# A change to a kernel

A Trainium2 kernel in raw Bass. Each change is traced through the code before it is run; then its result is given, and at the end why.

## The inputs

From the reference program:

~~~python
kernel_name = 'mk_conv_preact_d2_conv_nhwc64_81653b'
_drawn_inputs = setup_inputs
def setup_inputs(seed: int = 0):
    np.random.seed(seed)
    _w = jnp.asarray
    def _rec_inputs():
        import jax
        import jax.numpy as jnp
        _gk = jax.random.key(seed)
        x = -0.000125 + 0.9999 * jax.random.normal(jax.random.fold_in(_gk, 1), (8, 256, 256, 64), jnp.float32)
        return x
    x = _rec_inputs()
    def _L0_conv_setup():
        import jax, jax.numpy as jnp
        import numpy as np
        B, H, W, C = (8, 256, 256, 64)
        M1, M2 = (32, 32)
        SCALE = 1.0 / (C * C)
        def _compl_mul2d(inp, weights):
            return jnp.einsum('bxyi,ioxy->bxyo', inp, weights)
        key = jax.random.key(seed)
        ku, k1, k2, k3, k4 = jax.random.split(key, 5)
        u = jax.random.normal(ku, (B, H, W, C), dtype=jnp.float32)
        wshape = (C, C, M1, M2)
        w_pos_r = SCALE * jax.random.normal(k1, wshape, dtype=jnp.float32)
        w_pos_i = SCALE * jax.random.normal(k2, wshape, dtype=jnp.float32)
        w_neg_r = SCALE * jax.random.normal(k3, wshape, dtype=jnp.float32)
        w_neg_i = SCALE * jax.random.normal(k4, wshape, dtype=jnp.float32)
        return {'u': u, 'w_pos_r': w_pos_r, 'w_pos_i': w_pos_i, 'w_neg_r': w_neg_r, 'w_neg_i': w_neg_i}
    _L0_conv_all = _L0_conv_setup()
    _L0_conv_in = {k: v for k, v in _L0_conv_all.items() if k in ('w_pos_r', 'w_pos_i', 'w_neg_r', 'w_neg_i', )}
    del _L0_conv_all
    def _L1_conv_setup():
        import jax, jax.numpy as jnp
        import numpy as np
        from jax import lax
        N, H, W, C_IN = (16, 112, 112, 64)
        C_OUT, KSIZE, STRIDE, PAD = (64, 3, 1, 1)
        key = jax.random.key(seed)
        kx, kw = jax.random.split(key)
        x = jax.random.normal(kx, (N, H, W, C_IN), dtype=jnp.float32)
        fan_in = KSIZE * KSIZE * C_IN
        fan_out = KSIZE * KSIZE * C_OUT
        std = np.sqrt(2.0 / (fan_in + fan_out)).astype(np.float32)
        kernels = jax.random.normal(kw, (C_OUT, KSIZE, KSIZE, C_IN), dtype=jnp.float32) * std
        return {'x': x, 'kernels': kernels, 'mode': 0}
    _L1_conv_all = _L1_conv_setup()
    _L1_conv_in = {k: v for k, v in _L1_conv_all.items() if k in ('kernels', )}
    del _L1_conv_all
    return {
        "x": x,
        "L0_conv_w_pos_r": _L0_conv_in["w_pos_r"],
        "L0_conv_w_pos_i": _L0_conv_in["w_pos_i"],
        "L0_conv_w_neg_r": _L0_conv_in["w_neg_r"],
        "L0_conv_w_neg_i": _L0_conv_in["w_neg_i"],
        "L1_conv_kernels": _L1_conv_in["kernels"],
    }
def setup_inputs(seed=0):
    import zlib
    import numpy as np
    out = dict(_drawn_inputs(seed))
    spreads = {}
    factors = {'L0_conv_w_pos_r': 64.0,
     'L0_conv_w_pos_i': 64.0,
     'L0_conv_w_neg_r': 64.0,
     'L0_conv_w_neg_i': 64.0}
    for name, (base, spread) in spreads.items():
        noise = np.random.default_rng([zlib.crc32(name.encode()), seed]).standard_normal(out[name].shape)
        drawn = base * np.exp(spread * noise) if base else spread * noise
        out[name] = jnp.asarray(drawn.astype(out[name].dtype))
    for name, factor in factors.items():
        out[name] = (out[name] * factor).astype(out[name].dtype)
    return out
~~~

## The kernel

This version passes the check below. Parts that the changes do not touch are left out, as marked.

~~~python
import numpy as np
import concourse.bass as bass
from concourse import mybir
from contextlib import ExitStack
F32 = mybir.dt.float32
F32R = mybir.dt.float32r
F16 = mybir.dt.float16
ALU = mybir.AluOpType
ACT = mybir.ActivationFunctionType
AX = mybir.AxisListType
P = 128
B, H, W, C = 8, 256, 256, 64
NKX, NKY = 64, 32
NPIX = H * W
GRP = 2
NORM = float(GRP * NPIX)
EPS = 1e-5
RC = 16
CPI = H // RC
NCH = B * CPI
GIVEN = 1
KC = 4
MC = KC * NKY
WSCALE = 8192.0
CW = {}
# ... lines 26 to 30 left out
NCONST = _at
def constants():
    cst = np.zeros((P, NCONST), np.float64)
    def put(name, a):
        cst[:, CW[name][0]:CW[name][1]] = np.asarray(a).reshape(P, -1)
# ... lines 36 to 63 left out
class Chain:
    def __init__(self, eng, sem, before, steps):
        self.eng, self.sem, self.before, self.steps, self.n = eng, sem, before, steps, 0
    def __call__(self, ins):
        self.n += 1
        ins.then_inc(self.sem, 1)
        self.eng.wait_ge(self.sem, self.before + self.n)
    def end(self):
        assert self.n == self.steps, self.n
def program(nc, x, w_pos_r, w_pos_i, w_neg_r, w_neg_i, ker, cst_in, out):
    modes_x = nc.dram_tensor("modes_x", [B, P, NKX * NKY], F32, kind="Internal").ap()
    modes_o = nc.dram_tensor("modes_o", [3, B, NKX, NKY * C], F32, kind="Internal").ap()
    with ExitStack() as ctx:
        sb = lambda name, shape, dt=F32: ctx.enter_context(nc.sbuf_tensor(name, shape, dt))
        sem = lambda name: ctx.enter_context(nc.semaphore(name))
        ps = ctx.enter_context(nc.psum_tensor("ps", [P, 8, 512], F32))
# ... lines 80 to 91 left out
        with ExitStack() as ctx_am:
            room = ctx_am.enter_context(nc.sbuf_tensor("room", [P, 2 * C * MC], F32))
            w_first = [ctx_am.enter_context(nc.semaphore(f"w_in{u}")) for u in range(2)]
# ... lines 95 to 97 left out
def setup(nc, cst_in, ker, ps, cst, con, ones, halves, taps, w_sq, fi_hi, fi_lo):
    with ExitStack() as ctx:
        kw = ctx.enter_context(nc.sbuf_tensor("kw", [C, 9, 2, C], F32))
        w_part = ctx.enter_context(nc.sbuf_tensor("w_part", [P, 1], F32))
        w_junk = ctx.enter_context(nc.sbuf_tensor("w_junk", [P, 3 * 4 * C], F32))
        raw = ctx.enter_context(nc.sbuf_tensor("raw_taps", [P, 3, 4 * C], F32))
        sem = lambda name: ctx.enter_context(nc.semaphore(name))
# ... lines 105 to 108 left out
        def _(sync):
            sync.dma_start(cst[:, :], cst_in).then_inc(consts_in, 16)
            for r in range(2):
                sync.dma_start(kw[:, :, r, :], ker.rearrange("o y x i -> o (y x) i")).then_inc(kernels_in, 16)
        @block.tensor
        def _(pe):
            pe.wait_ge(consts_in, 16)
            pe.wait_ge(kernels_in, 32)
            ident64 = con("ident")[0:C, 0:C]
            for tap in range(9):
                last = nc.tensor.transpose(ps[:, tap // 8, (tap % 8) * C:(tap % 8 + 1) * C],
                                           kw[:, tap, :, :].rearrange("o r i -> o (r i)"), ident64)
            last.then_inc(turned, 1)
            pe.wait_ge(squared, 1)
            pe.wait_ge(filled, 2)
            nc.tensor.matmul(ps[:, 2, 0:1], halves[:, :], w_part[:, :], start=True, stop=True).then_inc(summed, 1)
        @block.vector
        def _(dve):
# ... lines 127 to 143 left out
            nc.vector.tensor_copy(part(0), raw[:, 0, :])
            nc.vector.tensor_copy(part(1), raw[:, 2, :]).then_inc(squared, 1)
            dve.wait_ge(squared, 2)
            nc.vector.tensor_tensor(raw[:, 0, :], raw[:, 0, :], raw[:, 2, :], ALU.add).then_inc(filled, 1)
# ... lines 148 to 158 left out
def weight_chunks(w_pair):
    return [w.rearrange("i o (m k) y -> m i o (k y)", k=KC) for w in w_pair]
def phase_a(nc, x, w_pos, modes_x, ps, con, con_in, ident, ones, mean0, dev0, room, w_first):
    NX = 8
    CB = 4
    CG = 16
    KB = 8
    NTR, NHG, NKB = C // CB, C // CG, NKY // KB
    FIRST = (0, 3)
    POOL_ADDS = (6, 9, 12, 15)
    DVE_ADDS = tuple(n for n in range(CPI) if n not in FIRST + POOL_ADDS)
    NDA, NPA = len(DVE_ADDS), len(POOL_ADDS)
    HDFT_AT = (1, 3, 6, 9)
    TURN_AT = (10, 11, 12, 13)
    SUMS_AT = 15
    RED_AT = 1
    x_v = x.rearrange("b (n r) (p j) c -> (b n) p r (j c)", r=RC, j=2)
    with ExitStack() as ctx:
        sb = lambda name, shape, dt=F32: ctx.enter_context(nc.sbuf_tensor(name, shape, dt))
        sem = lambda name: ctx.enter_context(nc.semaphore(name))
# ... lines 179 to 199 left out
        STATS = 6
# ... lines 201 to 204 left out
            def load(n, u):
                for half in (slice(0, RC // 2), slice(RC // 2, RC)):
                    sync.dma_start(xt[:, u, half, :], x_v[n][:, half]).then_inc(x_in[u], 16)
# ... lines 208 to 222 left out
        def _(pe):
            def over_h(b, q):
                pe.wait_ge(gh_even, b * (NTR // 2) + NTR // 2)
                pe.wait_ge(gh_odd, b * (NTR // 2) + NTR // 2)
                pe.wait_ge(xh_evac, b * NHG + (q + 1))
                pe.wait_ge(xc_ready, b + GIVEN)
                for n, (g, f) in enumerate(((0, 0), (0, 1), (1, 0), (1, 1))):
                    lo = 64 * g + 32 * f
                    last = nc.tensor.matmul(ps[:, 6 + q % 2, :], fh[:, g, f, :],
                                            gh[:, CG * q:CG * (q + 1), lo:lo + NKY], start=(n == 0), stop=(n == 3))
                last.then_inc(hdft_done, 1)
            def turn_modes(b, q):
                pe.wait_ge(xh_evac, b * NHG + (NHG + 2))
                pe.wait_ge(xc_evac, b * NKB + (q + 1))
                for i in range(KB // 2):
                    ky = KB * q + 2 * i
                    last = nc.tensor.transpose(ps[:, 2 + q % 2, i * P:(i + 1) * P],
                                               xh[:, ky:ky + 2, :].rearrange("p y c -> p (y c)"), ident)
                last.then_inc(mode_turned, 1)
            def sums(b):
                pe.wait_ge(xc_evac, b * NKB + (NKB + 2))
                pe.wait_ge(red_ready, b + 1 + GIVEN)
                nc.tensor.matmul(ps[:, 6, 0:1], red4[:, :, :, :].rearrange("p a g e -> p (a g e)"),
                                 ones[:, 0:1], start=True, stop=True)
                nc.tensor.matmul(ps[:, 6, 1:2], con("pair_re"), xc[:, 0, 0:1],
                                 start=True, stop=True).then_inc(sums_done, 1)
            def rest(b, n):
                if n in HDFT_AT:
                    over_h(b, HDFT_AT.index(n))
                if n in TURN_AT:
                    turn_modes(b, TURN_AT.index(n))
                if n == SUMS_AT:
                    sums(b)
            def image(b, first=False):
                for n in range(CPI):
                    pe.wait_ge(x_in[n % NX], (b * (CPI // NX) + n // NX) * 32 + 32)
                    pe.wait_ge(dft_evac, b * CPI + (n + 1))
                    for j in range(2):
                        for g in range(2):
                            last = nc.tensor.matmul(ps[64 * g:64 * g + 64, n % 2, :], fw[:, j, :],
                                                    xt[:, n % NX, 8 * g:8 * g + 8, C * j:C * j + C],
                                                    start=(j == 0), stop=(j == 1))
                    last.then_inc(dft_done, 1)
                    if not first:
                        rest(b - 1, n)
                pe.wait_ge(dft_evac, b * CPI + (CPI + 2))
                for q in range(NTR):
                    if q >= 4:
                        pe.wait_ge((gh_even, gh_odd)[q % 2], b * (NTR // 2) + ((q - 4) // 2 + 1))
                    for i in range(CB):
                        last = nc.tensor.transpose(ps[:, 2 + q % 4, i * P:(i + 1) * P], gw[:, CB * q + i, :], ident)
                    last.then_inc(turned, 1)
# ... lines 275 to 280 left out
        def _(act):
            def take_modes(b, q):
                if q == 0:
                    act.wait_ge(xc_stored, b * 16 + 16)
                act.wait_ge(mode_turned, b * NKB + (q + 1) + GIVEN)
                bank = ps[:, 2 + q % 2, :].rearrange("p (y f k) -> p f k y", y=KB // 2, f=2)
                for f in range(2):
                    for e in range(2):
                        last = nc.scalar.activation(xc[C * f:C * f + C, :, KB * q + e:KB * (q + 1):2],
                                                    bank[C * e:C * e + C, f, :, :], ACT.Copy)
                last.then_inc(xc_evac, 1)
            def image(b, first=False):
                for n in range(CPI):
                    act.wait_ge(x_in[n % NX], (b * (CPI // NX) + n // NX) * 32 + 32)
                    if n in FIRST:
                        act.wait_ge(acc_summed[FIRST.index(n)], b + GIVEN)
                        to = acc[:, FIRST.index(n), :]
                    elif n in POOL_ADDS:
                        act.wait_ge(sq_pool_added, b * NPA + POOL_ADDS.index(n) + GIVEN)
                        to = sq[:, 2, :]
                    else:
                        k = DVE_ADDS.index(n)
                        act.wait_ge(sq_added, b * NDA + max(k - 1, 0) + GIVEN)
                        to = sq[:, k % 2, :]
                    nc.scalar.activation(to, xt[:, n % NX, :, :].rearrange("p r e -> p (r e)"),
                                         ACT.Square).then_inc(sq_done, 1)
                    if not first and n - 1 in TURN_AT:
                        take_modes(b - 1, TURN_AT.index(n - 1))
                act.wait_ge(hdft_done, b * NHG + GIVEN)
                for q in range(0, NTR, 2):
                    act.wait_ge(turned, b * NTR + (q + 1) + GIVEN)
                    nc.scalar.activation(gh[:, CB * q:CB * (q + 1), :].rearrange("p c k -> p (c k)"),
                                         ps[:, 2 + q % 4, :], ACT.Copy).then_inc(gh_even, 1)
# ... lines 314 to 320 left out
            def add(b, n):
                if n in DVE_ADDS:
                    k = DVE_ADDS.index(n)
                    dve.wait_ge(sq_done, b * CPI + (n + 1))
                    dve.wait_ge(sq_added, b * NDA + k + GIVEN)
                    nc.vector.tensor_tensor(acc[:, 0, :], acc[:, 0, :], sq[:, k % 2, :], ALU.add).then_inc(sq_added, 1)
            def reduce(b, i):
                if i == 0:
                    dve.wait_ge(sq_added, b * NDA + NDA + GIVEN)
                    dve.wait_ge(red_ready, b + GIVEN)
                else:
                    dve.wait_ge(sq_pool_added, b * NPA + NPA + GIVEN)
                nc.vector.tensor_reduce(red[:, i, :], acc[:, i, :].rearrange("p (m g e) -> p g m e", g=C // GRP, e=GRP),
                                        AX.XY, ALU.add).then_inc(acc_summed[i], 1)
            def group(b):
                for i in range(2):
                    dve.wait_ge(acc_summed[i], b + 1 + GIVEN)
                dve.wait_ge(sums_done, b + GIVEN)
                for a in range(2):
                    part = lambda i: red[:, i, :].unsqueeze(2).broadcast_to([P, C // GRP, GRP])
                    last = nc.vector.tensor_tensor(red4[:, a, :, :], part(0), part(1), ALU.add)
                last.then_inc(red_ready, 1)
            def take_h(b, q):
                if q == 0:
                    dve.wait_ge(mode_turned, b * NKB + GIVEN)
                dve.wait_ge(hdft_done, b * NHG + (q + 1) + GIVEN)
                nc.vector.tensor_copy(xh[:, :, CG * q:CG * (q + 1)],
                                      ps[:, 6 + q % 2, :].rearrange("p (c y) -> p y c", c=CG)).then_inc(xh_evac, 1)
# ... lines 349 to 359 left out
            def rest(b, n):
                if n == RED_AT:
                    reduce(b, 1)
                    group(b)
                if n - 1 in HDFT_AT:
                    take_h(b, HDFT_AT.index(n - 1))
            def image(b, first=False):
                dve.wait_ge(turned, b * NTR + GIVEN)
                for n in range(CPI):
                    dve.wait_ge(dft_done, b * CPI + (n + 1))
                    nc.vector.tensor_copy(gw[:, :, 8 * n:8 * n + 8],
                                          ps[:, n % 2, :].rearrange("p (r c) -> p c r", c=C)).then_inc(dft_evac, 1)
                    if 1 <= n < CPI - 1:
                        add(b, n - 1)
                    if not first:
                        rest(b - 1, n)
                dve.wait_ge(hdft_done, b * NHG + GIVEN)
                for q in range(1, NTR, 2):
                    dve.wait_ge(turned, b * NTR + (q + 1) + GIVEN)
                    nc.vector.tensor_copy(gh[:, CB * q:CB * (q + 1), :].rearrange("p c k -> p (c k)"),
                                          ps[:, 2 + q % 4, :]).then_inc(gh_odd, 1)
                add(b, CPI - 2)
                if not first:
                    stats(b - 1)
                reduce(b, 0)
# ... lines 385 to 397 left out
            def adds(b):
                for k, n in enumerate(POOL_ADDS):
                    pool.wait_ge(sq_done, b * CPI + (n + 1))
                    pool.wait_ge(sq_pool_added, b * NPA + k + GIVEN)
                    nc.gpsimd.tensor_tensor(acc[:, 1, :], acc[:, 1, :], sq[:, 2, :], ALU.add).then_inc(sq_pool_added, 1)
            def store(b):
                pool.wait_ge(xc_ready, b + 1 + GIVEN)
                pool.dma_start(modes_x[b], xc[:, :, :].rearrange("p k y -> p (k y)")).then_inc(xc_stored, 16)
# ... lines 406 to 412 left out
def phase_m(nc, w_pos, w_neg, modes_x, modes_o, ps, con, con_in, dev0, room, w_first):
    NM = NKX // KC
    NW = 4
    TQ = 4
    KT = NKY // TQ
    with ExitStack() as ctx:
        sb = lambda name, shape, dt=F32: ctx.enter_context(nc.sbuf_tensor(name, shape, dt))
        sem = lambda name: ctx.enter_context(nc.semaphore(name))
# ... lines 421 to 437 left out
        HALF = NM // 2
        @block.sync
        def _(sync):
            def load_w(sign, m_half, u):
                for ri in range(2):
                    sync.dma_start(wt(u)[C * ri:C * ri + C, :, :], w_v[sign][ri][m_half]).then_inc(w_in[u], 16)
            def load_x(m, u):
                sync.dma_start(xs[:, u, :, :], xs_v[m]).then_inc(xs_in[u], 16)
            def multiplied(n):
                sync.wait_ge(o_done, n * KC + (KC + GIVEN))
# ... lines 448 to 524 left out
def phase_b(nc, x, out, modes_x, modes_o, ps, con, con_in, ident, ones, halves, taps, w_sq, mean0, dev0, fi_hi, fi_lo):
    RB = 8
    NB = H // RB
    BB = 4
    NIT = NB // BB
    OB = 2
    NY = H // 4
    RING = 16
    ZW = W + 2
    PH = P
    PARTS = (2, 3, 0, 1)
    NP = len(PARTS)
    NV = NP - 1
    NOT = NKY // 8
    NTB = C // 4
    NF = 3
    Y0, S0, CV = 0, 2, 4
    x_v = x.rearrange("b (n r) (p j) c -> b n p j r c", r=RC, j=2)
    out_v = out.rearrange("b (n r) (p j) c -> b n p r (j c)", r=RB, j=2)
    with ExitStack() as ctx:
        sb = lambda name, shape, dt=F32: ctx.enter_context(nc.sbuf_tensor(name, shape, dt))
        sem = lambda name: ctx.enter_context(nc.semaphore(name))
# ... lines 547 to 555 left out
        zh = sb("b_zh", [P, RING, NP, PH], F16)
        zl = sb("b_zl", [P, RING, NP, PH], F16)
        wh = sb("b_wh", [P, NP, 4, C], F16)
        wl = sb("b_wl", [P, NP, 4, C], F16)
        next_wh = sb("b_next_wh", [P, NP, 4, C], F16)
        next_wl = sb("b_next_wl", [P, NP, 4, C], F16)
        wc = sb("b_wc", [P, 2, C])
        m1 = sb("b_m1", [P, RB * C])
        diag = sb("b_diag", [P, C])
        seed = sb("b_seed", [1, OB, 8])
        mrow = sb("b_mrow", [P, C])
        next_mrow = sb("b_next_mrow", [P, C])
        ob = sb("b_ob", [P, OB, RB, 2 * C])
        col = {n: sc[:, i:i + 1] for i, n in enumerate(
            ("a_rest", "a_ky0", "a_mirror", "a_dc", "part", "dc", "mean", "mean_d", "var", "sd", "sigma", "rstd",
             "w1", "w2", "fro", "froot", "f", "inv_f", "sigma_f", "neg_inv_f", "next_rstd", "next_inv_f", "next_neg_inv_f"))}
        om_in, xm_in = sem("om_in"), sem("xm_in")
        x_in = [sem(f"bx_in{u}") for u in range(2)]
        oc_turned, oc_evac = sem("oc_turned"), sem("oc_evac")
        part_ready, group_done, var_ready, sd_ready = map(sem, ("part_ready", "group_done", "b_var_ready", "sd_ready"))
        sig_done, fro_ready, froot_ready = map(sem, ("sig_done", "fro_ready", "froot_ready"))
        mean_ready, mrow_done, om_fixed, next_ready = map(sem, ("mean_ready", "mrow_done", "om_fixed", "next_ready"))
        f_ready, next_wh_ready = sem("f_ready"), sem("next_wh_ready")
        rstd_ready, scale_ready, wh_ready, wl_ready = map(sem, ("rstd_ready", "scale_ready", "wh_ready", "wl_ready"))
        t_done, t_hi, t_lo, ts_ready = map(sem, ("t_done", "t_hi", "t_lo", "ts_ready"))
        y_done, y_evac, v_sum, v_diff = map(sem, ("y_done", "y_evac", "v_sum", "v_diff"))
        m1_evac, m1_ready = sem("m1_evac"), sem("m1_ready")
        z_hi, z_lo, conv_done, out_evac = map(sem, ("z_hi", "z_lo", "conv_done", "out_evac"))
        out_stored = [sem(f"out_stored{u}") for u in range(OB)]
        bstep, cleared = sem("bstep"), sem("cleared")
        block = ctx.enter_context(nc.Block())
        YG = 8
        YE = 2
        SLOT = 4
        CG = NP + 1
        STEPS = 36
        y_order = lambda last: [[n for n in (2 * kk + 3, 2 * kk + 4) if not (last and n >= 2 * BB)] for kk in range(BB)]
        t_banks_of = lambda bn: 6 if isinstance(bn, int) and bn == 0 else 2
        T_AT = {(kk, i): [5 * kk + i + 1] for kk in range(BB - 1) for i in range(-1, NP)}
        T_AT[BB - 2, NP - 1].append(NTB - 1)
        @block.sync
        def _(sync):
            def load_x(b, n, u):
                for j in range(2):
                    sync.dma_start(xt[:, u, j, :, :], x_v[b, n][:, j]).then_inc(x_in[u], 16)
            def body(b, it, last=False, more=True):
                for kk in range(BB):
                    if kk % 2 == 0 and not (last and not more):
                        sync.wait_ge(y_done, b * NY + it * (2 * BB) + (2 * kk + 4 + YG))
                        if last:
                            load_x(b + 1, kk // 2, kk // 2)
                        else:
                            load_x(b, it * 2 + (kk // 2 + 2), kk // 2)
                    sync.wait_ge(out_evac, b * (NV * NB) + it * (NV * BB) + NV * (kk + 1) + NV)
                    sync.dma_start(out_v[b, it * BB + kk], ob[:, kk % OB, :, :]).then_inc(out_stored[kk % OB], 16)
            def image(b, more=True):
                with sync.Fori(0, NIT - 1) as it:
                    body(b, it)
                body(b, NIT - 1, last=True, more=more)
# ... lines 615 to 625 left out
        def _(pe):
            def turn_modes(bn, q):
                if q == 0:
                    pe.wait_ge(om_in, bn * 64 + 64)
                    pe.wait_ge(t_lo, bn * NTB + GIVEN)
                if q >= 2:
                    pe.wait_ge(oc_evac, bn * NOT + (q - 1))
                for i in range(4):
                    ky = 8 * q + 2 * i
                    last = nc.tensor.transpose(ps[:, S0 + q % 2, i * P:(i + 1) * P],
                                               om[:, 0, ky:ky + 2, :].rearrange("p y c -> p (y c)"), ident)
                last.then_inc(oc_turned, 1)
            def group_sums(bn):
                pe.wait_ge(part_ready, bn + 1 + GIVEN)
                nc.tensor.matmul(ps[:, S0, 0:1], con("pair_all"), col["part"], start=True, stop=True)
                nc.tensor.matmul(ps[:, S0, 1:2], con("pair_re"), col["dc"], start=True, stop=True).then_inc(group_done, 1)
            def norm_sums(bn):
                pe.wait_ge(var_ready, bn + 1)
                nc.tensor.matmul(ps[:, S0, 2:3], halves[:, :], col["var"], start=True, stop=True).then_inc(sig_done, 1)
                pe.wait_ge(mean_ready, bn + 1)
                nc.tensor.matmul(ps[:, S0 + 1, 0:C], ones[:, :], diag[:, :], start=True, stop=True).then_inc(mrow_done, 1)
            def t_bank(bn, q):
                if q == 0:
                    pe.wait_ge(om_fixed, bn + 1)
                    pe.wait_ge(fro_ready, bn + 1)
                if q >= t_banks_of(bn):
                    pe.wait_ge(t_lo, bn * NTB + (q - t_banks_of(bn) + 1) + GIVEN)
                for i in range(2):
                    for half in range(2):
                        c = 2 * q + i + half * (C // 2)
                        last = nc.tensor.matmul(ps[64 * half:64 * half + 64, S0 + q % t_banks_of(bn), i * H:(i + 1) * H],
                                                om[:, :, :, c].rearrange("p f y -> p (f y)"), con("eh"),
                                                start=True, stop=True)
                last.then_inc(t_done, 1)
            def y_bank(b, it, n):
                u = (n // 4) % 2
                if n % 4 == 0:
                    pe.wait_ge(x_in[u], b * (CPI // 2 * 32) + it * 32 + (n // 8 * 32 + 32))
                pe.wait_ge(ts_ready, b * NB + it * BB + (n // 2 + 1) + GIVEN)
                pe.wait_ge(y_evac, b * NY + it * (2 * BB) + (n + 1))
                bank = Y0 + n % 2
                for k in range(2):
                    r = (n % 4) * 4 + 2 * k
                    for jj in range(2):
                        j = 1 - jj
                        nc.tensor.matmul(ps[:, bank, k * W + jj * P:k * W + (jj + 1) * P],
                                         xt[:, u, j, r:r + 2, :].rearrange("p r c -> p (r c)"), ident, is_transpose=True,
                                         start=(k == 0 and jj == 0), stop=False, skip_group_check=True)
                for k in range(2):
                    r = (n % 2) * 4 + 2 * k
                    for f in (fi_hi, fi_lo):
                        last = nc.tensor.matmul(ps[:, bank, k * W:(k + 1) * W],
                                                ts[:, (n // 2) % 4, r:r + 2, :].rearrange("p r c -> p (r c)"), f[:, :],
                                                start=False, stop=(f is fi_lo and k == 1), skip_group_check=True)
                last.then_inc(y_done, 1)
            def product(b, it, kk, i, first_block, last_block):
                blocks = b * NB + it * BB + kk
                if i == 0:
                    pe.wait_ge(z_lo, b * NY + it * (2 * BB) + (2 * kk + (2 if last_block else 3)) + SLOT)
                    if first_block:
                        pe.wait_ge(wh_ready, b + 1)
                        pe.wait_ge(wl_ready, b + 1)
                    pe.wait_ge(m1_evac, blocks + GIVEN)
                else:
                    pe.wait_ge(out_evac, blocks * NV + i)
                pairs = range(4 * kk - (0 if first_block else 1), 4 * kk + (4 if last_block else 5))
                pairs = sorted(pairs, key=lambda q: not 4 * kk <= q < 4 * kk + 4)
                part = PARTS[i]
                n, total = 0, 3 * len(pairs)
                for z, w in ((zh, wh), (zl, wh), (zh, wl)):
                    for pair in pairs:
                        row = 2 * pair - 1 - RB * kk
                        q0, q1 = max(0, -row), min(4, RB - row)
                        last = nc.tensor.matmul(
                            ps[:, CV + i, (row + q0) * C:(row + q1) * C],
                            z[:, pair % RING, part, :],
                            w[:, part, q0:q1, :].rearrange("p q o -> p (q o)"),
                            start=(n == 0), stop=(n == total - 1), skip_group_check=True)
                        n += 1
                last.then_inc(conv_done, 1)
            def body(b, it, number=None, more=True):
                last = number == NIT - 1
                for kk, banks in enumerate(y_order(last)):
                    for n in banks:
                        y_bank(b, it, n)
                    at = (number, kk) if more else None
                    for i in range(-1, NP):
                        if i >= 0:
                            product(b, it, kk, i, number == 0 and kk == 0, last and kk == BB - 1)
                        if i == 1:
                            if at in ((0, 2), (0, 3)):
                                turn_modes(b + 1, 2 * kk - 4)
                                turn_modes(b + 1, 2 * kk - 3)
                            if at == (2, 0):
                                group_sums(b + 1)
                            if at == (2, 1):
                                norm_sums(b + 1)
                        if last and more:
                            for q in T_AT.get((kk, i), ()):
                                t_bank(b + 1, q)
                            if kk == BB - 1:
                                for n in {1: (0, 1), 2: (2,)}.get(i, ()):
                                    y_bank(b + 1, 0, n)
            def image(b, more=True):
                body(b, 0, 0, more)
                body(b, 1, 1, more)
                body(b, 2, 2, more)
                with pe.Fori(3, NIT - 1) as it:
                    body(b, it)
                body(b, NIT - 1, NIT - 1, more)
            for q in range(NOT):
                turn_modes(0, q)
            group_sums(0)
            norm_sums(0)
            for q in range(NTB):
                t_bank(0, q)
            for n in range(NF):
                y_bank(0, 0, n)
            with pe.Fori(0, B - 1) as b:
                image(b)
            image(B - 1, more=False)
        def z_slot(t, n):
            return t[:, (2 * n) % RING:(2 * n) % RING + 2, :, :].rearrange("p k v e -> p (k v e)")
        def v_slot(n):
            return vb[:, n % 4, :, :, :].rearrange("p k v e -> p (k v e)")
        @block.scalar
        def _(act):
            def load_om(bn):
                act.wait_ge(t_done, bn * NTB + GIVEN)
                for form in range(2):
                    for ri in range(2):
                        act.dma_start(om[NKX * ri:NKX * ri + NKX, form, :, :].rearrange("p y o -> p (y o)"),
                                      modes_o[form + ri, bn]).then_inc(om_in, 16)
            def load_xm(bn):
                act.wait_ge(part_ready, bn + GIVEN)
                act.dma_start(xm[:, :, :].rearrange("p k y -> p (k y)"), modes_x[bn]).then_inc(xm_in, 16)
            def take_modes(bn, q):
                if q == 0:
                    act.wait_ge(part_ready, bn + GIVEN)
                act.wait_ge(oc_turned, bn * NOT + (q + 1))
                bank = ps[:, S0 + q % 2, :].rearrange("p (y f k) -> p f k y", y=4, f=2)
                for f in range(2):
                    last = nc.scalar.activation(oc[C * f:C * f + C, :, 8 * q:8 * q + 8:2], bank[0:C, f, :, :], ACT.Copy)
                for f in range(2):
                    last = nc.scalar.activation(oc[C * f:C * f + C, :, 8 * q + 1:8 * q + 8:2], bank[C:P, f, :, :], ACT.Copy)
                last.then_inc(oc_evac, 1)
            def roots(bn):
                act.wait_ge(var_ready, bn + 1)
                nc.scalar.activation(col["sd"], col["var"], ACT.Sqrt).then_inc(sd_ready, 1)
                act.wait_ge(fro_ready, bn + 1)
                nc.scalar.activation(col["froot"], col["fro"], ACT.Sqrt).then_inc(froot_ready, 1)
            def high_weights(bn):
                act.wait_ge(f_ready, bn + 1)
                if not isinstance(bn, int):
                    act.wait_ge(wh_ready, bn)
                nc.scalar.activation(next_wh[:, :, :, :], taps[:, :, :, :], ACT.Copy, scale=col["f"]).then_inc(next_wh_ready, 1)
            def t_high(bn, q):
# ... lines 783 to 791 left out
                last.then_inc(t_hi, 1)
            def rows(b, it, m):
                act.wait_ge(y_done, b * NY + it * (2 * BB) + (2 * m + 2))
                nc.scalar.activation(ts[:, m % 4, :, :], th[:, bass.ds(it * (BB * RB) + m * RB, RB), :].bitcast(F32), ACT.Copy)\
                    .then_inc(ts_ready, 1)
            def first_rows(bn, m):
                if m == 0:
                    act.wait_ge(t_lo, bn * NTB + NTB + GIVEN)
                rows(bn, 0, m)
            def take_y(b, it, n):
                act.wait_ge(y_done, b * NY + it * (2 * BB) + (n + 1 + YG))
                for s in (v_sum, v_diff):
                    act.wait_ge(s, b * NY + it * (2 * BB) + (n - 1 + SLOT))
                nc.scalar.activation(yb[:, n % 2, :, 1:1 + W], ps[:, Y0 + n % 2, :].rearrange("p (k w) -> p k w", k=2),
                                     ACT.Copy, scale=col["rstd"]).then_inc(y_evac, 1)
            def high(b, it, n, blocks):
                for s in (v_sum, v_diff):
                    act.wait_ge(s, b * NY + it * (2 * BB) + (n + 1 + SLOT))
                act.wait_ge(conv_done, blocks * NP + CG)
                nc.scalar.activation(z_slot(zh, n), v_slot(n), ACT.Copy).then_inc(z_hi, 1)
            def take_m1(b, it, kk):
                act.wait_ge(conv_done, b * (NP * NB) + it * (NP * BB) + (NP * kk + 1) + CG)
                act.wait_ge(out_evac, b * (NV * NB) + it * (NV * BB) + NV * kk + 1)
                nc.scalar.activation(m1[:, :], ps[:, CV, :], ACT.Copy, scale=col["inv_f"]).then_inc(m1_evac, 1)
            def low_weights(b):
                act.wait_ge(next_ready, b + 1)
                act.wait_ge(conv_done, b * (NP * NB) + CG)
                nc.scalar.activation(wl[:, :, :, :], next_wl[:, :, :, :], ACT.Copy).then_inc(wl_ready, 1)
            def body(b, it, number=None, more=True):
                last = number == NIT - 1
                for kk, banks in enumerate(y_order(last)):
                    t_banks = lambda i: T_AT.get((kk, i), ()) if last and more else ()
                    blocks = b * NB + it * BB + (kk - 1)
                    if number == 0 and kk == 0:
                        low_weights(b)
                    if not (last and kk + 3 >= BB):
                        rows(b, it, kk + 3)
                    for n in banks:
                        take_y(b, it, n)
                    for q in t_banks(-1):
                        t_high(b + 1, q)
                    if number == 0 and kk == 0:
                        act.wait_ge(scale_ready, b + 1)
                    take_m1(b, it, kk)
                    for n in banks[:1]:
                        high(b, it, n, blocks)
                    for q in t_banks(0):
                        t_high(b + 1, q)
                    for n in banks[1:]:
                        high(b, it, n, blocks)
                    for i in range(1, NP):
                        for q in t_banks(i):
                            t_high(b + 1, q)
                    if last and more and kk == BB - 1:
                        first_rows(b + 1, 0)
                        act.wait_ge(rstd_ready, b + 2)
                        take_y(b + 1, 0, 0)
                        first_rows(b + 1, 1)
                        take_y(b + 1, 0, 1)
                        high(b + 1, 0, 0, blocks - 1)
                        take_y(b + 1, 0, 2)
                        high(b + 1, 0, 1, blocks - 1)
                        first_rows(b + 1, 2)
                        high(b + 1, 0, 2, blocks - 1)
                    at = (number, kk) if more else None
                    if at == (0, 0):
                        load_om(b + 1)
                    if at == (0, 1):
                        load_xm(b + 1)
                    if at in ((0, 2), (0, 3)):
                        take_modes(b + 1, 2 * kk - 4)
                        take_modes(b + 1, 2 * kk - 3)
                    if at == (2, 2):
                        roots(b + 1)
                    if at == (NIT - 1, 0):
                        high_weights(b + 1)
            def image(b, more=True):
                body(b, 0, 0, more)
                body(b, 1, 1, more)
                body(b, 2, 2, more)
                with act.Fori(3, NIT - 1) as it:
                    body(b, it)
                body(b, NIT - 1, NIT - 1, more)
# ... lines 875 to 893 left out
        def _(dve):
            v = nc.vector
            def terms_rest(bn, step):
                dve.wait_ge(oc_evac, bn * NOT + NOT)
                dve.wait_ge(xm_in, bn * 16 + 16)
                step(v.tensor_tensor(col["dc"], oc[:, 0, 0:1], xm[:, 0, 0:1], ALU.add))
                step(v.scalar_tensor_tensor(xm[:, :, 1:], xm[:, :, 1:], 2.0, oc[:, :, 1:], ALU.mult, ALU.add))
            def sum_rest(bn, step):
                step(v.scalar_tensor_tensor(xm[:, :, 1:], xm[:, :, 1:], 1.0, oc[:, :, 1:], ALU.mult, ALU.mult,
                                            accum_out=col["a_rest"]))
# ... lines 904 to 913 left out
                step(v.scalar_tensor_tensor(col["part"], col["a_rest"], 2.0, col["w2"], ALU.mult, ALU.add))
                v.memset(sc[:, 47:48], 0.0).then_inc(part_ready, 1)
            def moments(bn, step):
                dve.wait_ge(group_done, bn + 1)
                step(v.tensor_scalar(col["mean_d"], ps[:, S0, 1:2], 1.0 / NORM, None, ALU.mult))
                step(v.tensor_tensor(col["mean"], col["mean_d"], mean0[:, bass.ds(bn, 1)], ALU.add))
                step(v.scalar_tensor_tensor(col["w1"], ps[:, S0, 0:1], 1.0 / NPIX, dev0[:, bass.ds(bn, 1)], ALU.mult, ALU.add))
                step(v.tensor_tensor(col["w2"], col["mean_d"], col["mean_d"], ALU.mult))
                step(v.scalar_tensor_tensor(col["w1"], col["w1"], 1.0 / NORM, col["w2"], ALU.mult, ALU.subtract))
                step(v.tensor_scalar(col["var"], col["w1"], 0.0, EPS, ALU.max, ALU.add))
                v.tensor_scalar(diag[:, :], con("diag_top"), col["mean"], None, ALU.mult).then_inc(mean_ready, 1)
                v.memset(sc[:, 47:48], 0.0).then_inc(var_ready, 1)
            def fix_modes(bn, step):
                dve.wait_ge(mrow_done, bn + 1)
                dve.wait_ge(bstep, step.before + step.n)
                step(v.tensor_copy(next_mrow[:, :], ps[:, S0 + 1, 0:C]))
                step(v.scalar_tensor_tensor(om[0:1, 0, 0, :], next_mrow[0:1, :], float(-NPIX), om[0:1, 0, 0, :], ALU.mult, ALU.add))
# ... lines 931 to 950 left out
            def weights(bn, step):
                if not isinstance(bn, int):
                    dve.wait_ge(wl_ready, bn)
                flat = lambda t: t[:, :, :, :].rearrange("p a q o -> p (a q o)")
                dve.wait_ge(next_wh_ready, bn + 1)
                step(v.scalar_tensor_tensor(flat(next_wl), flat(taps), col["f"], flat(next_wh), ALU.mult, ALU.subtract))
# ... lines 957 to 973 left out
            def t_low(bn, q):
                dve.wait_ge(t_hi, bn * NTB + (q + 1))
                for half in range(2):
                    c = 2 * q + half * (C // 2)
                    mine, other = slice(64 * half, 64 * half + 64), slice(64 * (1 - half), 64 * (1 - half) + 64)
                    last = v.tensor_tensor(th[other, :, c:c + 2],
                                           ps[mine, S0 + q % t_banks_of(bn), :].rearrange("p (c h) -> p h c", c=2),
                                           th[mine, :, c:c + 2].bitcast(F32), ALU.subtract)
                last.then_inc(t_lo, 1)
            def switch_rstd(bn):
                dve.wait_ge(next_ready, bn + 1)
                dve.wait_ge(y_evac, bn * NY + YE)
                v.tensor_copy(col["rstd"], col["next_rstd"]).then_inc(rstd_ready, 1)
            def switch_weights(b):
                dve.wait_ge(next_ready, b + 1)
                dve.wait_ge(conv_done, b * (NP * NB) + CG)
                v.tensor_copy(wh[:, :, :, :].rearrange("p a q o -> p (a q o)"),
                              next_wh[:, :, :, :].rearrange("p a q o -> p (a q o)")).then_inc(wh_ready, 1)
            def switch_scales(b):
                dve.wait_ge(out_evac, b * (NV * NB) + NV)
                v.tensor_copy(col["inv_f"], col["next_inv_f"])
                v.tensor_copy(col["neg_inv_f"], col["next_neg_inv_f"])
                v.tensor_copy(mrow[:, :], next_mrow[:, :]).then_inc(scale_ready, 1)
                dve.wait_ge(scale_ready, b + 1)
            def sums(b, it, n):
                dve.wait_ge(y_evac, b * NY + it * (2 * BB) + (n + 1 + YE))
                dve.wait_ge(z_lo, b * NY + it * (2 * BB) + (n + 1))
                even, odd = yb[:, n % 2, :, 1 + PH:1 + W], yb[:, n % 2, :, 1:1 + PH]
                v.tensor_tensor(vb[:, n % 4, :, 2, :], even, odd, ALU.add)
                v.tensor_tensor(vb[:, n % 4, :, 3, :], even, odd, ALU.subtract).then_inc(v_sum, 1)
            def low(b, it, n):
                dve.wait_ge(z_hi, b * NY + it * (2 * BB) + (n + 1))
                v.tensor_tensor(z_slot(zl, n), v_slot(n), z_slot(zh, n), ALU.subtract).then_inc(z_lo, 1)
            def take(b, it, kk, i):
                blocks = b * NB + it * BB + kk
                dve.wait_ge(conv_done, blocks * NP + (i + 1) + CG)
                bank = ps[:, CV + i, :].rearrange("p (r o) -> p r o", o=C)
                start = m1[:, :].rearrange("p (r o) -> p r o", o=C)
                even, odd = ob[:, kk % OB, :, 0:C], ob[:, kk % OB, :, C:2 * C]
                if i == 1:
                    dve.wait_ge(out_stored[kk % OB], (b * (NB // OB) + it * (BB // OB) + kk // OB) * 16 + 16)
                    dve.wait_ge(m1_ready, blocks + 1)
                    v.scalar_tensor_tensor(even, bank, col["inv_f"], start, ALU.mult, ALU.add)
                    v.scalar_tensor_tensor(odd, bank, col["neg_inv_f"], start, ALU.mult, ALU.add).then_inc(out_evac, 1)
                else:
                    dve.wait_ge(out_evac, blocks * NV + NV + 1)
                    side, scale = ((even, col["inv_f"]), (odd, col["neg_inv_f"]))[i - 2]
                    v.scalar_tensor_tensor(side, bank, scale, side, ALU.mult, ALU.add).then_inc(out_evac, 1)
            def body(b, it, number=None, step=None, after_image=True):
                last = number == NIT - 1
                for kk, banks in enumerate(y_order(last)):
                    t_banks = lambda i: T_AT.get((kk, i), ()) if last and step else ()
                    new_image = number == 0 and kk == 0
                    before = (b - 1, NIT - 1, BB - 1) if new_image else (b, it - 1 if kk == 0 else it, (kk - 1) % BB)
                    if new_image:
                        switch_weights(b)
                        if after_image:
                            take(*before, 1)
                    if after_image or not new_image:
                        take(*before, 2)
                    if last and step and kk == BB - 1:
                        switch_rstd(b + 1)
                        sums(b + 1, 0, 0)
                        sums(b + 1, 0, 1)
                    for n in banks[:1]:
                        sums(b, it, n)
                    if after_image or not new_image:
                        take(*before, 3)
                    if new_image:
                        switch_scales(b)
                    for n in banks[1:]:
                        sums(b, it, n)
                    if last and step and kk == BB - 1:
                        low(b + 1, 0, 0)
                        sums(b + 1, 0, 2)
                        low(b + 1, 0, 1)
                        low(b + 1, 0, 2)
                    for q in t_banks(-1):
                        t_low(b + 1, q)
                    for n in banks[:1]:
                        low(b, it, n)
                    for q in t_banks(0):
                        t_low(b + 1, q)
                    for n in banks[1:]:
                        low(b, it, n)
                    for i in range(1, NP):
                        for q in t_banks(i):
                            t_low(b + 1, q)
                        if i == 1 and not (last and kk == BB - 1):
                            take(b, it, kk, 1)
                    at = (number, kk) if step else None
                    for when, piece in (((0, 3), terms_rest), ((1, 1), sum_rest), ((1, 3), sum_ky0), ((2, 0), moments),
                                        ((2, 1), fix_modes), ((2, 3), scales), ((NIT - 1, 1), weights),
                                        ((NIT - 1, 2), centre)):
                        if at == when:
                            piece(b + 1, step)
            def image(b, more=True, after_image=True):
                step = Chain(dve, bstep, (b + 1) * STEPS, STEPS) if more else None
                body(b, 0, 0, step, after_image)
                body(b, 1, 1, step)
                body(b, 2, 2, step)
                with dve.Fori(3, NIT - 1) as it:
                    body(b, it)
                body(b, NIT - 1, NIT - 1, step)
# ... lines 1078 to 1100 left out
        def _(pool):
            def diffs(b, it, n):
                pool.wait_ge(y_evac, b * NY + it * (2 * BB) + (n + 1 + YE))
                pool.wait_ge(z_lo, b * NY + it * (2 * BB) + (n + 1))
                cols = yb[:, n % 2, :, :].rearrange("p k (g e) -> p k g e", g=2)
                nc.gpsimd.tensor_tensor(vb[:, n % 4, :, 0:2, :], cols[:, :, :, 0:PH], cols[:, :, :, 1:1 + PH], ALU.subtract)\
                    .then_inc(v_diff, 1)
            def add_mean(b, it, kk):
                pool.wait_ge(m1_evac, b * NB + it * BB + (kk + 1) + GIVEN)
                rows = m1[:, :].rearrange("p (r o) -> p r o", o=C)
                nc.gpsimd.tensor_tensor(rows, rows, mrow[:, :].unsqueeze(1).broadcast_to([P, RB, C]), ALU.add)\
                    .then_inc(m1_ready, 1)
            def body(b, it, first=False, last=False, more=True):
                for kk, banks in enumerate(y_order(last)):
                    for n in banks:
                        diffs(b, it, n)
                    if first and kk == 0:
                        pool.wait_ge(scale_ready, b + 1)
                    add_mean(b, it, kk)
                if last and more:
                    for n in range(NF):
                        diffs(b + 1, 0, n)
            def image(b, more=True):
                body(b, 0, first=True)
                with pool.Fori(1, NIT - 1) as it:
                    body(b, it)
                body(b, NIT - 1, last=True, more=more)
# ... lines 1128 to 1132 left out
_INS = ["x", "L0_conv_w_pos_r", "L0_conv_w_pos_i", "L0_conv_w_neg_r", "L0_conv_w_neg_i", "L1_conv_kernels"]
def kernel(**inputs):
# ... lines 1135 to 1141 left out
    for name, a in arrays.items():
        args.append(nc.dram_tensor(name, a.shape, mybir.dt.from_np(a.dtype), kind="ExternalInput").ap())
    out = nc.dram_tensor("out", (B, H, W, C), F32, kind="ExternalOutput").ap()
# ... lines 1145 to 1148 left out
~~~

## The check

Each version is built for the chip and then run in the instruction-level simulator with its race detector on. The run must end, and the outputs must be finite and agree with the reference within bounds. A version can fail by a data race, a semaphore race, a deadlock, NaN or inf, wrong values, a read of memory that it has not written, or a refusal by the build. The simulator fills memory that was never written with NaN and refuses most reads of bytes that still belong to an earlier tile.

## Change 1, to the kernel above

~~~diff
--- before.py
+++ after.py
@@ -581,6 +581,7 @@
         y_done, y_evac, v_sum, v_diff = map(sem, ("y_done", "y_evac", "v_sum", "v_diff"))
         m1_evac, m1_ready = sem("m1_evac"), sem("m1_ready")
         z_hi, z_lo, conv_done, out_evac = map(sem, ("z_hi", "z_lo", "conv_done", "out_evac"))
+        half_done = sem("half_done")
         out_stored = [sem(f"out_stored{u}") for u in range(OB)]
         bstep, cleared = sem("bstep"), sem("cleared")
         block = ctx.enter_context(nc.Block())
@@ -678,31 +679,39 @@
                                                 ts[:, (n // 2) % 4, r:r + 2, :].rearrange("p r c -> p (r c)"), f[:, :],
                                                 start=False, stop=(f is fi_lo and k == 1), skip_group_check=True)
                 last.then_inc(y_done, 1)
-            def product(b, it, kk, i, first_block, last_block):
+            def half_products(b, it, kk, i, swap, first_block, last_block):
                 blocks = b * NB + it * BB + kk
-                if i == 0:
-                    pe.wait_ge(z_lo, b * NY + it * (2 * BB) + (2 * kk + (2 if last_block else 3)) + SLOT)
-                    if first_block:
-                        pe.wait_ge(wh_ready, b + 1)
-                        pe.wait_ge(wl_ready, b + 1)
-                    pe.wait_ge(m1_evac, blocks + GIVEN)
+                if swap == 0:
+                    if i == 0:
+                        pe.wait_ge(z_lo, b * NY + it * (2 * BB) + (2 * kk + (2 if last_block else 3)) + SLOT)
+                        if first_block:
+                            pe.wait_ge(wh_ready, b + 1)
+                            pe.wait_ge(wl_ready, b + 1)
+                        pe.wait_ge(m1_evac, blocks + GIVEN)
+                    pe.wait_ge(out_evac, blocks * NV + (i + 1))
                 else:
-                    pe.wait_ge(out_evac, blocks * NV + i)
-                pairs = range(4 * kk - (0 if first_block else 1), 4 * kk + (4 if last_block else 5))
-                pairs = sorted(pairs, key=lambda q: not 4 * kk <= q < 4 * kk + 4)
-                part = PARTS[i]
-                n, total = 0, 3 * len(pairs)
-                for z, w in ((zh, wh), (zl, wh), (zh, wl)):
-                    for pair in pairs:
-                        row = 2 * pair - 1 - RB * kk
-                        q0, q1 = max(0, -row), min(4, RB - row)
-                        last = nc.tensor.matmul(
-                            ps[:, CV + i, (row + q0) * C:(row + q1) * C],
-                            z[:, pair % RING, part, :],
-                            w[:, part, q0:q1, :].rearrange("p q o -> p (q o)"),
-                            start=(n == 0), stop=(n == total - 1), skip_group_check=True)
-                        n += 1
-                last.then_inc(conv_done, 1)
+                    pe.wait_ge(half_done, blocks * 4 + (i + 2))
+                upper = [(4 * kk + d, q0, q1) for d, q0, q1 in ((1, 0, 3), (2, 0, 3), (3, 0, 3), (0, 1, 3), (4, 0, 1))
+                         if not (last_block and d == 4)]
+                lower = [(4 * kk + d, q0, q1) for d, q0, q1 in ((0, 1, 4), (1, 1, 4), (2, 1, 4), (3, 1, 3), (-1, 3, 4))
+                         if not (first_block and d == -1)]
+                def tile(rows, side, pair, q0, q1, z, w, begins, ends):
+                    row = 2 * pair - 1 - RB * kk
+                    part = PARTS[side]
+                    mm = nc.tensor.matmul(
+                        ps[:, CV + side, (row + q0) * C:(row + q1) * C],
+                        z[rows, pair % RING, part, :],
+                        w[rows, part, q0:q1, :].rearrange("p q o -> p (q o)"),
+                        start=begins and swap == 0, stop=ends and swap == 1, skip_group_check=True)
+                    if ends:
+                        mm.then_inc(conv_done if swap else half_done, 1)
+                top, bottom = slice(0, C), slice(C, P)
+                streams = ((bottom, lower, i), (top, upper, i + 1)) if swap else ((top, upper, i), (bottom, lower, i + 1))
+                for n, (z, w) in enumerate(((zh, wh), (zl, wh), (zh, wl))):
+                    for k in range(5):
+                        for rows, list_, side in streams:
+                            if k < len(list_):
+                                tile(rows, side, *list_[k], z, w, n == 0 and k == 0, n == 2 and k == len(list_) - 1)
             def body(b, it, number=None, more=True):
                 last = number == NIT - 1
                 for kk, banks in enumerate(y_order(last)):
@@ -711,7 +720,7 @@
                     at = (number, kk) if more else None
                     for i in range(-1, NP):
                         if i >= 0:
-                            product(b, it, kk, i, number == 0 and kk == 0, last and kk == BB - 1)
+                            half_products(b, it, kk, (i % 2) * 2, i // 2, number == 0 and kk == 0, last and kk == BB - 1)
                         if i == 1:
                             if at in ((0, 2), (0, 3)):
                                 turn_modes(b + 1, 2 * kk - 4)
~~~

### Trace

1. Hunks in order.
   - A semaphore `half_done` is created.
   - `product` becomes `half_products(b, it, kk, i, swap, ...)`. It touches banks CV+0..3 (4 to 7), `zh`, `zl`, `wh`, `wl`, and semaphores `z_lo`, `wh_ready`, `wl_ready`, `m1_evac`, `out_evac`, `half_done`, `conv_done`. Each K=128 matmul becomes K=64 matmuls on partitions 0..63 or 64..127.
   - The caller passes `(i % 2) * 2, i // 2`, so loop indices 0,1,2,3 give (i,swap) = (0,0), (2,0), (0,1), (2,1).

2. Do the lists cover all taps? Partitions 0..63 hold the even row of a pair and 64..127 the odd one. `row = 2*pair - 1 - RB*kk` is 2d-1.
   - Upper: d=1 writes rows 1..3, d=2 rows 3..5, d=3 rows 5..7, d=0 with q 1..2 rows 0..1, d=4 with q=0 row 7.
   - Lower: d=0 rows 0..2, d=1 rows 2..4, d=2 rows 4..6, d=3 with q 1..2 rows 6..7, d=-1 with q=3 row 0.
   - Output row 0 gets input rows -1, 0, 1 and output row 7 gets 6, 7, 8. The omitted blocks are an even row at q=3 and an odd row at q=0, which a three-row filter never reaches. Their weights should be zero, though the code that fills `taps` is left out.

3. Operands: lhsT is `z[rows, pair % RING, part, :]`, 64 x 128, and rhs is `w[rows, part, q0:q1, :]`, starting at the same partition, 0 or 64. At most 192 fp32 columns go into one bank. This is legal row tiling.

4. Do start flags spoil accumulation? In swap 0 the first top matmul on side i and the first bottom matmul on side i+1 carry start. Each bank sees one start; later matmuls overwrite clear columns and add to set ones. The Trainium skill's PSUM page describes this per-bank clearing. Swap 1 has no start, so it adds on. Closed by `start=begins and swap == 0`.

5. Do two row tiles hit one bank at once? Within a call, top and bottom use different banks. Swap 1 exchanges them, after `pe.wait_ge(half_done, blocks * 4 + (i + 2))`. Each swap-0 call adds 2 to `half_done`: block 0 needs 2 for i=0 and 4 for i=2; block 1 needs 6 and 8. Matmuls complete in program order on TensorE, as its page states, so count 2 means the first pair. Closed.

6. Is a bank overwritten before it is evacuated? `out_evac` starts at 3: the store for block 0 waits for `NV + NV` = 6 while three takes occur. Block k's pair 0 waits 3k+1 (take 1 of block k-1) plus `m1_evac` for side 0. Pair 2 waits 3k+3, takes 2 and 3. Both match what the banks need.

7. When does `conv_done` rise? Before, it rose after loop index 0. Now only swap 1 increments it, so side 0's increment comes in loop index 2. With the starting credit of `CG` = 5, block 0 reaches 6 only then. Whatever PE does after indices 0 and 1 must not depend on a consumer of that increment.

8. Middle blocks: PE issues `y_bank(2kk+3)` and `y_bank(2kk+4)`, then index 0 waits for `z_lo` through n=2kk+2, which the DVE produced in the preceding trip. Index 1 waits for take 3 of the previous block, which the DVE issues before any `low` of this trip. Then index 2 gives `conv_done`, and ACT passes `take_m1`. No cycle.

9. Last body, kk=0..2: `T_AT` puts `t_bank(b+1, 5kk)` at -1, 5kk+1 at 0, 5kk+2 at 1. ACT issues `t_high(5kk)` before `take_m1` but `t_high(5kk+1)` after it. Does PE at index 1 need the latter? `t_bank` 5kk+2 waits `t_lo` for q-2 = 5kk (two banks, since b+1 is symbolic in the image loop). That needs `t_high(5kk)`, ahead of `take_m1`. `t_bank` 5kk+1 needs q = 5kk-1 from the preceding trip. Then index 2 runs and `take_m1` passes. `t_bank` 5kk+3 needs 5kk+1, by then available. Closed, though with little slack.

10. Last body, kk=3, b=0, it=7, more true. PE: `y_order(last)[3]` is empty, index 0 runs (0,0), index 1 runs (2,0), with only `half_done` raised. After index 1 comes `for n in {1: (0, 1), 2: (2,)}.get(i, ())`, giving `y_bank(b + 1, 0, 0)`. That waits `ts_ready` at `1*32 + 0 + (0 // 2 + 1) + GIVEN` = 34.
    Who raises `ts_ready`? Only `rows`. Image 0 gives m=0..2 through `first_rows` and the rest through `rows(b, it, kk + 3)`, 32 in all. With a credit of 1 (its setting is in omitted lines; a larger one would let PE read `ts` before the write), the value is 33. The 34th is `first_rows(b + 1, 0)`.

11. Where does ACT issue that? In kk=3 of the last body, `rows` is skipped by `not (last and kk + 3 >= BB)`, `banks` is empty, and the next instruction is `take_m1(b, it, kk)`. It waits `conv_done >= 0 + 7*16 + (12 + 1) + 5` = 130. After block 30, `conv_done` is 5 + 31*4 = 129. The 130th count comes from block 31's swap 1, at index 2, behind the stuck `y_bank`. `first_rows(b + 1, 0)` is after `take_m1` in ACT's stream.
    So PE waits for ACT's `ts_ready` and ACT waits for PE's `conv_done`. The cycle closes on every schedule, at the end of image 0. In the old order, index 0 had already raised `conv_done` to 130.

12. Remaining place: order of `conv_done` in the last block. `upper` drops d=4 and has 4 entries, `lower` has 5. In swap 1, top on side i+1 ends at k=3 and increments before bottom on side i at k=4. The first count would then release `take_m1` while PE still writes row 0 of bank 4: a PSUM race. For all other blocks, bottom ends first or at the same k ahead of top. That fault sits in index 2 of the last block, after the place where PE has stopped in step 11, so it is not reached in image 0.

13. Weights and ring reuse: `switch_weights` and `high` count complete blocks through `conv_done`, and four increments per block remain. These hold.

14. Ranking: the PE/ACT cycle at block 31 of image 0 is certain and is met first; the reversed increment order is second and hidden behind it. Blocks 0 to 30 should run cleanly. The forecast is a deadlock.

Verdict before the run: it deadlocks (chance of passing: 3 in 100).

### Result

The version deadlocked.

~~~text
DeadlockException: Deadlock detected!
simulate(): machine quiescent with 41 timeline(s) still parked — deadlock:
  core 0 I-10365: parked on SemWait { wait: SyncWait { sync_type: semaphore, id: 183, ant_name: Some("conv_done"), wait_mode: sem_ge_reg, wait_value: None, wait_reg: Some("Activation_tmp_10361") }, receive_overhead_ns: 4 }
  core 0 I-11801: parked on SemWait { wait: SyncWait { sync_type: semaphore, id: 176, ant_name: Some("y_evac"), wait_mode: sem_ge_imm, wait_value: Some(67), wait_reg: None }, receive_overhead_ns: 11 }
  core 0 I-13833: parked on SemWait { wait: SyncWait { sync_type: semaphore, id: 179, ant_name: Some("m1_evac"), wait_mode: sem_ge_reg, wait_value: None, wait_reg: Some("Pool_tmp_13830") }, receive_overhead_ns: 35 }
  core 0 I-14083: parked on SemWait { wait: SyncWait { sync_type: semaphore, id: 184, ant_name: Some("out_evac"), wait_mode: sem_ge_reg, wait_value: None, wait_reg: Some("SP_tmp_2590") }, receive_overhead_ns: 0 }
  core 0 I-6216: parked on SemWait { wait: SyncWait { sync_type: semaphore, id: 184, ant_name: Some("out_evac"), wait_mode: sem_ge_reg, wait_value: None, wait_reg: Some("PE_tmp_6213") }, receive_overhead_ns: 29 }
[cut]
~~~

## Trying a fix

The message parks PE on `out_evac`, ahead of step 10's `ts_ready`. DVE's immediate 67 is `sums(1, 0, 0)`: 64 + 1 + `YE`. It precedes `take(*before, 3)`, so `out_evac` stands at 95, while block 31's index 1, (2, 0), needs 31*3 + 3 = 96. ACT's `take_y(b + 1, 0, 0)` would supply 67 but follows `take_m1`, which needs `conv_done` 130 against 129. The caller's `(i % 2) * 2, i // 2` set this off by starting banks 6 and 7 before banks 4 and 5 are finished and before the next image's `y_bank` calls. Finishing sides 0 and 1 at indices 0 and 1 breaks both this cycle and step 11's. Step 12's reversed increments would then be reached, so both streams must end at k=4.

~~~diff
--- before.py
+++ after.py
@@ -711,6 +711,7 @@
                     for k in range(5):
                         for rows, list_, side in streams:
-                            if k < len(list_):
-                                tile(rows, side, *list_[k], z, w, n == 0 and k == 0, n == 2 and k == len(list_) - 1)
+                            at = k - 5 + len(list_)
+                            if at >= 0:
+                                tile(rows, side, *list_[at], z, w, n == 0 and at == 0, n == 2 and k == 4)
             def body(b, it, number=None, more=True):
                 last = number == NIT - 1
@@ -721,5 +722,5 @@
                     for i in range(-1, NP):
                         if i >= 0:
-                            half_products(b, it, kk, (i % 2) * 2, i // 2, number == 0 and kk == 0, last and kk == BB - 1)
+                            half_products(b, it, kk, (i // 2) * 2, i % 2, number == 0 and kk == 0, last and kk == BB - 1)
                         if i == 1:
                             if at in ((0, 2), (0, 3)):
~~~

Index 1 now needs only `half_done` from index 0 and raises `conv_done` to 131, so ACT fills `ts_ready` and `y_evac`, DVE reaches take 3, and index 2 finds 96. The `half_done` thresholds still match, two counts per pair. Right-aligned streams finish side i before side i+1 in every block. Index 0 waits for take 1 as before. The remaining risks are the left-out `taps` fill and hazards in later images that the deadlock hid. Chance of passing: 88 in 100.

The patched version passed the check.

The run confirms that both waiting rings are gone and no race shows; it was not run on a chip. The patch cures the fault. It gives up the other pair's call between a pair's two swaps: swap 1 now waits on the call just before it. The aligned lists were not tested alone, and "must end at k=4" is too strong: side i has only to finish first. The totals 95 and 129 rest on credits set in left-out lines.

## Why change 1 failed

In-order streams hang when each waits for a count that another issues behind its own wait; the rule comes from the code. The Trainium skill's page on debugging hangs lists unsatisfiable waits as a cause, so a chip would hang too. Before the change, `product` asked for the previous block's take 3 only at index 3, after `conv_done` had risen and the next image's `y_bank` calls were issued.

The trace in hindsight. Right outcome, wrong first wait: PE never reaches the `y_bank` of steps 10 and 11.

Step 10's account of index 1, "index 1 runs (2,0), with only `half_done` raised", is false: PE stops there on `out_evac`. Step 11's "behind the stuck `y_bank`" and "So PE waits for ACT's `ts_ready`", step 12's "after the place where PE has stopped in step 11" and step 14's "is met first" are false for the same reason. Step 8 checked take 3 for middle blocks only; the last trip was left untested.

The `ts_ready` cycle (34 against 33) is a real second cycle, hidden in this run and removed in the patched version by finishing sides 0 and 1 at index 1. It rests on a credit set in omitted lines. Step 2's zero weights rest on omitted lines too.

Step 12's reversed increments hold in the code; the patched version aligns both lists to end at `k == 4`, bottom first in swap 1, so lacks them.

To carry over. When a change moves a wait earlier in a stream, or an awaited increment later, recompute the waits it touches at the loop's boundaries as well as in a middle trip, and check what each stream issues before the increment that another awaits.
